# A change to a kernel

A Trainium2 kernel in raw Bass. Each change is traced through the code before it is run; then its result is given, and at the end why.

## The inputs

The reference program's inputs, by name, type and shape:

~~~text
L0_attn_query: float32 [32, 256, 128]
L0_attn_W_qkv: float32 [384, 128]
L0_attn_b_qkv: float32 [384]
L0_attn_W_out: float32 [128, 128]
L0_attn_b_out: float32 [128]
L0_attn_quantum_weights: float32 [4, 8, 8]
L0_attn_photonic_phases: float32 [16, 128]
L0_attn_entanglement_gates: float32 [3, 8, 4]
L0_attn_superposition_logits: float32 [4]
L0_ffn_w_gate: int32 [384, 128]
L0_ffn_w_up: int32 [384, 128]
L0_ffn_w_down: int32 [128, 384]
L1_attn_Wq: float32 [128, 128]
L1_attn_Wk: float32 [128, 128]
L1_attn_Wv: float32 [128, 128]
L1_attn_Wo: float32 [128, 128]
L1_ffn_Wg: float32 [8, 128]
L1_ffn_W1: float32 [8, 128, 512]
L1_ffn_b1: float32 [8, 512]
L1_ffn_W2: float32 [8, 512, 128]
L1_ffn_b2: float32 [8, 128]
~~~

## The kernel

This version passes the check below. Parts that the changes do not touch are left out, as marked.

~~~python
from contextlib import ExitStack
import concourse.bass as bass
from concourse import mybir
F32 = mybir.dt.float32
BF16 = mybir.dt.bfloat16
U32 = mybir.dt.uint32
I32 = mybir.dt.int32
ALU = mybir.AluOpType
ACT = mybir.ActivationFunctionType
AX = mybir.AxisListType.X
P = 128
T = 2
E = 128
NH, HD = 8, 16
NC = 4
DEPTH = 3
GW = (NH - 1) * HD
HID = 384
NCH = HID // P
H1N, DK = 16, 8
NPAIR = H1N // 2
NX, CAP, FF = 8, 64, 512
NF = FF // P
GRP = 8
EPS = 1e-5
SIGN = 0x80000000
MASKED = 1e30
SEQ = [h for r in (0, 2, 1, 3) for h in range(r, 16, 4)]
TWO_PI = 6.283185307179586
PI_HALF = TWO_PI / 4
TURN_HI = 6.28125
TURN_LO = TWO_PI - TURN_HI
ROUND = 12582912.0
ARENA = 30464
DVE_A_STEPS = 15
DVE_C_STEPS = 19
DVE_B_STEPS = 12
DVE_D_STEPS = 8
POOL_START = "A7"
ACT_START = "A3S1A3"
PE_START = "S2A1S1A1S1"
DVE_START = "S1A2S5A2S2A2S1A2S1A2S1A2S1A2S1A2S1A1S1"
POOL_ORDER = "A1C2B1A4C1B1A2C1D1C1D1"
ACT_ORDER = "E7A1E1A1E3A1E5B1E4B1E3C1A1E2B1E3C1E3B1A1E2C1E6A1E1B1D1C1D1C1D2"
PE_ORDER = "E4A1E1A1E6B1E4B1E7B1E2B1E3C1E1C1E1C1E1C1D1C1D1C1D1C2D2C2"
DVE_ORDER = "C1A1C1A1C1B1C1E1B1E1C2A1E1C1A1C1E1C2E1C2A1C1E1A1C1B1C1B1A1C1E1A1C2B1C1B1C1E1B1A1C1A1C2B2A2C2A1D2C2D3C1A2C2D2A1D2A1C1"
def build(nc, A, out):
    x_in = A["L0_attn_query"]
    B = x_in.shape[0]
    ROWS = min(P, B * NX)
    HALVES = B * NX // ROWS
    NG = B // GRP
    assert B % GRP == 0 and ROWS * HALVES == B * NX
    ctx = ExitStack()
    with ctx:
        def sb(name, shape, dt=F32):
            return ctx.enter_context(nc.sbuf_tensor(name, shape, dt))
        def psum(name, shape, dt=F32):
            return ctx.enter_context(nc.psum_tensor(name, shape, dt))
        sems = {}
        def S(name):
            if name not in sems:
                sems[name] = ctx.enter_context(nc.semaphore(name))
            return sems[name]
        arena = sb("arena", [P, ARENA])
        def carver(at=None):
            at = [0] if at is None else list(at)
            def carve(name, shape, dt=F32):
                n = 1
                for s in shape[1:]:
                    n *= s
                words = n if dt != BF16 else n // 2
                a = arena[0:shape[0], at[0]:at[0] + words]
                at[0] += words
                assert at[0] <= ARENA, (name, at[0])
                if dt != F32:
                    a = a.bitcast(dt)
                names = "abcde"[:len(shape) - 1]
                return a if len(shape) == 2 else a.rearrange(
                    f"p ({' '.join(names)}) -> p {' '.join(names)}", **dict(zip(names, shape[1:])))
            carve.at = at
            return carve
        first, third = carver(), carver()
        x3_d = nc.dram_tensor("x3_scratch", (B, T * P, E), F32, kind="Internal").ap()
        xn4_d = nc.dram_tensor("xn4_scratch", (B, T * P, E), F32, kind="Internal").ap()
        w_qkv_t = sb("w_qkv_t", [P, 3 * E])
        w_out_t = sb("w_out_t", [P, NC, E])
# ... lines 88 to 93 left out
        w1 = sb("w1", [P, NX, FF])
# ... lines 95 to 100 left out
        ident = sb("ident", [P, P])
# ... lines 102 to 121 left out
        NWP = 3
# ... lines 123 to 177 left out
        x3 = sb("x3", [P, T, E])
# ... lines 179 to 197 left out
        r_sum = first("r_sum", [P, T])
        r_inv = first("r_inv", [P, T])
        gate_p_all = sb("gate_p_all", [P, T, B * NX])
        x_rows = [third(f"x_rows_{i}", [P, NX, E]) for i in range(4)]
        x_sel = third("x_sel", [P, NX, GRP, CAP])
        g_rows = third("g_rows", [P, HALVES, 256])
        g_left = third("g_left", [P, HALVES, 256])
        g_val = third("g_val", [P, HALVES, CAP])
        g_at = third("g_at", [P, HALVES, CAP], U32)
        g_twice = third("g_twice", [P, HALVES, 2, 2 * CAP])
        b2_all = third("b2_all", [P, NX, E])
        token_ids = third("token_ids", [P, T * P])
        row_of_batch = third("row_of_batch", [P, B // 2, NX // 2, 2])
        chosen_row = third("chosen_row", [P, B // 2 * NX], U32)
        spread_at = third("spread_at", [P, B // 2 * NX])
        spread_gate = third("spread_gate", [P, B // 2 * NX])
        h_act = third("h_act", [P, 2, NF, GRP * CAP])
        y_exp = third("y_exp", [P, NX // 2, GRP // 2, 2, E])
        x3_pair = [third(f"x3_pair_{i}", [P, 2, T, E]) for i in range(2)]
        y_out = [third(f"y_out_{i}", [P, 2, T, E]) for i in range(2)]
        spread = third("spread", [P, GRP // 2, 2, NX // 2, T * P])
        raw = start("raw", [P, 384])
        raw_bias = start("raw_bias", [P, 3])
        raw_out = start("raw_out", [P, 128])
# ... lines 222 to 233 left out
        pa = psum("pa", [P, T, 512])
        pb = psum("pb", [P, 512])
        pc = psum("pc", [P, 512])
        pd = psum("pd", [P, 4, 512])
        def chain(sem, steps):
            n = [0]
            def link(eng, b, ins):
                n[0] += 1
                k = n[0]
                ins.then_inc(S(sem), 1)
                yield
                eng.wait_ge(S(sem), b * steps + k)
            return link, n
        def setup_sync(sp):
            def load(dst, src, name="w_in"):
                sp.dma_start(dst, src, allow_slow_non_contiguous=True).then_inc(S(name), 16)
            flat = lambda a, n: A[n].rearrange(a)
            load(raw[:, 0:384].rearrange("p (c e) -> p c e", c=3), A["L0_attn_W_qkv"].rearrange("(c p) e -> p c e", p=P), "qkv_in")
# ... lines 252 to 261 left out
        W_IN = 9 * 16
        def setup_scalar_dma(act):
            def load(dst, src):
                act.dma_start(dst, src, allow_slow_non_contiguous=True).then_inc(S("row_in"), 16)
            flat = lambda a, n: A[n].rearrange(a)
            load(row[:, 0:16], flat("a b -> (a b)", "L0_attn_photonic_phases")[0:15 * 129 + 1:129].rearrange("(o n) -> o n", o=1))
            load(row[:, 16:112], flat("a b c -> (a b c)", "L0_attn_entanglement_gates").rearrange("(o n) -> o n", o=1))
            load(row[:, 112:116], flat("a b c -> (a b c)", "L0_attn_quantum_weights")[0:3 * 64 + 1:64].rearrange("(o n) -> o n", o=1))
            load(row[:, 116:120], A["L0_attn_superposition_logits"].rearrange("(o n) -> o n", o=1))
            load(row[:, 120:248], A["L0_attn_b_out"].rearrange("(o n) -> o n", o=1))
        def load_experts(sp):
            sp.dma_start(w1[:, :, :], A["L1_ffn_W1"].rearrange("e h f -> h e f")).then_inc(S("experts_in"), 16)
            sp.dma_start(w2[:, :, :, :], A["L1_ffn_W2"].rearrange("e (c p) h -> p e c h", p=P)).then_inc(S("experts_in"), 16)
            with nc.allow_non_contiguous_dma("4096 single words, once"):
                sp.dma_start(b1[:, :, :], A["L1_ffn_b1"].rearrange("e (c p) -> p e c", p=P)).then_inc(S("experts_in"), 16)
            sp.dma_start(b2_row[:, :], A["L1_ffn_b2"].rearrange("(o e) h -> o (e h)", o=1)).then_inc(S("experts_in"), 16)
        EXPERTS_IN = 4 * 16
        def setup_gpsimd(g):
            def step(ins):
                ins.then_inc(S("pool_setup"), 1)
            step(g.memset(ident[:, :], 0.0))
            step(g.memset(ident_b[:, :], 0.0))
            step(g.memset(mask_qk[:, :, :], 0.0))
            step(g.memset(neg_half[:, :], -0.5))
            step(g.memset(eps_t[:, :], EPS))
            step(g.memset(minus_one[:, :], -1.0))
            g.wait_ge(S("pool_setup"), 6)
            for m in (ident, ident_b):
                step(g.affine_select(out=m[:, :], in_=m[:, :], compare_op=ALU.not_equal, fill=1.0, base=0,
                                     pattern=[[-1, P]], channel_multiplier=1))
            step(g.affine_select(out=mask_qk[:, :, :], in_=mask_qk[:, :, :], compare_op=ALU.is_ge, fill=MASKED, base=0,
                                 pattern=[[0, 2], [-1, P]], channel_multiplier=1))
            g.wait_ge(S("pool_setup"), 9)
        POOL_SETUP = 9
        def setup_vector(v):
            n = [0]
            def link(ins):
                n[0] += 1
                ins.then_inc(S("dve_setup"), 1)
                v.wait_ge(S("dve_setup"), n[0])
# ... lines 302 to 387 left out
        def setup_scalar(act):
            act.wait_ge(S("angles"), 1)
            act.activation(sines, ang, ACT.Sin).then_inc(S("sines"), 1)
            act.activation(tmp[:, 48:52], tmp[:, 44:48], ACT.Exp).then_inc(S("sup_exp"), 1)
            yield
# ... lines 393 to 417 left out
        def norm_scale(g, u, mv, var, rstd, shift, steps, done):
            g.tensor_tensor(var[:, :], mv[:, :, 1], eps_t[:, :], ALU.add).then_inc(S(steps), 1)
            g.tensor_tensor(shift[:, :], mv[:, :, 0], minus_one[:, :], ALU.mult).then_inc(S(steps), 1)
            g.wait_ge(S(steps), 3 * u + 2)
            g.tensor_tensor(rstd[:, :], var[:, :], neg_half[:, 0:2], ALU.pow).then_inc(S(steps), 1)
            g.wait_ge(S(steps), 3 * u + 3)
            g.tensor_tensor(shift[:, :], shift[:, :], rstd[:, :], ALU.mult).then_inc(S(done), 1)
        def norm_apply(act, src, rstd, shift, dst, done):
            for t in range(T):
                act.activation(dst[:, t, :], src[:, t, :], ACT.Identity, scale=rstd[:, t:t + 1], bias=shift[:, t:t + 1])\
                    .then_inc(S(done), 1)
# ... lines 429 to 432 left out
        def vector_a(v, b):
            count_a[0] = 0
            L = lambda ins: link_a(v, b, ins)
# ... lines 436 to 495 left out
        def vector_c(v, b):
            count_c[0] = 0
            L = lambda ins: link_c(v, b, ins)
# ... lines 499 to 558 left out
        def prod4(t, k):
            return prod[:, t, k, :].rearrange("p (i j d) -> p i j d", i=NH, d=HD)
        def over_j(a):
            return heads(a).unsqueeze(2).broadcast_to([P, NH, NH, HD])
        def over_i(a):
            return heads(a).unsqueeze(1).broadcast_to([P, NH, NH, HD])
        ON_POOL = (3, 7)
        def weighted(eng, t, c):
            k = t * NC + c
            return eng.tensor_tensor(wprod[:, k % NWP, :].rearrange("p (j i d) -> p j i d", j=NH, d=HD),
                                     amps[:, c, t, :, :].rearrange("p i j -> p j i").unsqueeze(3).broadcast_to([P, NH, NH, HD]),
                                     v_enc[:, t, :].rearrange("p (j d) -> p j d", d=HD).unsqueeze(2).broadcast_to([P, NH, NH, HD]),
                                     ALU.mult)
        def vector_clip(v, b, t):
            v.wait_ge(S("a_mag"), 2 * b + t + 1)
            yield from link_c(v, b, v.tensor_scalar(mag[:, t, :], mag[:, t, :], 1e-6, 1.0, ALU.max, ALU.min))
            v.scalar_tensor_tensor(clipped[:, t, :].bitcast(U32), pa[:, t, :].bitcast(U32), SIGN,
                                   mag[:, t, :].bitcast(U32), ALU.bitwise_and, ALU.bitwise_or).then_inc(S("a_clip"), 1)
# ... lines 577 to 690 left out
        def vector_norm(v, b, n, src):
            k0 = count_b[0]
            for t in range(T):
                count_b[0] += 1
                v.bn_stats(stats_b[:, t, :], src[:, t, :]).then_inc(S("dve_b"), 1)
            yield
            v.wait_ge(S("dve_b"), b * DVE_B_STEPS + k0 + 2)
            v.memset(spare[:, n:n + 1], 0.0).then_inc(S("dve_b"), 1)
            count_b[0] += 1
            for t in range(T):
                count_b[0] += 1
                v.bn_aggr(mv_b[:, t, :], stats_b[:, t, :]).then_inc(S("dve_b"), 1)
        FFN_PARTS = ((slice(0, 2), slice(0, 2)), (slice(2, 3), slice(0, 1)))
        def vector_b(v, b):
            count_b[0] = 0
            L = lambda ins: link_b(v, b, ins)
# ... lines 707 to 724 left out
        def vector_e(v, b):
            for n in range(NPAIR):
                s = slice(2 * (n % 2), 2 * (n % 2) + 2)
                if n:
                    yield
                v.wait_ge(S("b_s"), NPAIR * b + n + 1)
                v.tensor_reduce(n_max[:, 0, 2 * n:2 * n + 2], pd[:, s, 0:128], AX, ALU.min)
                v.tensor_reduce(n_max[:, 1, 2 * n:2 * n + 2], pd[:, s, 128:384], AX, ALU.min).then_inc(S("b_m"), 1)
            yield
        def vector_d(v, b):
            count_d[0] = 0
            L = lambda ins: link_d(v, b, ins)
# ... lines 737 to 776 left out
        def gpsimd_b(g, b):
            for n in range(2):
                g.wait_ge(S("dve_b"), b * DVE_B_STEPS + (5, 12)[n])
                norm_scale(g, 2 * b + n, mv_b, var_b, rstd_b, shift_b, "b_scale", "b_rstd")
                yield
        def gpsimd_d(g, b):
            g.wait_ge(S("dve_d"), b * DVE_D_STEPS + 6)
            norm_scale(g, b, mv_d, var_d, rstd_d, shift_d, "d_scale", "d_rstd")
            yield
            g.wait_ge(S("b_rinv"), b + 1)
            g.tensor_tensor(gate_p_all[:, :, bass.ds(b * NX, NX)], r_exp[:, :, :],
                            r_inv[:, :].unsqueeze(2).broadcast_to([P, T, NX]), ALU.mult).then_inc(S("b_gate"), 1)
            yield
# ... lines 790 to 823 left out
            def exponents(s):
                n = s // 2
                bank = pd[:, 2 * (n % 2) + s % 2, :]
                if s % 2 == 0:
                    act.wait_ge(S("b_m"), NPAIR * b + n + 1)
                if s >= 3:
                    act.wait_ge(S("b_p_read"), H1N * b + s - 2)
                p = p_raw[:, s % 3, :]
                act.activation(p[:, 0:128], bank[:, 0:128], ACT.Exp, bias=n_max[:, 0, s:s + 1], scale=-1.0)
                act.activation(p[:, 128:384], bank[:, 128:384], ACT.Exp, bias=n_max[:, 1, s:s + 1], scale=-1.0)\
                    .then_inc(S("b_e"), 1)
            def turned(s):
                act.wait_ge(S("b_p_read"), H1N * b + s + 1)
                if s >= 8:
                    act.wait_ge(S("b_pv"), 4 * b + s // 4 - 1)
                act.activation(p_t[:, s % 8, :], pb[:, 0:384], ACT.Copy).then_inc(S("b_pt"), 1)
# ... lines 840 to 910 left out
            def on_diagonal(o):
                return o.rearrange("p (a n) -> p a n", n=P)[:, 0:3:2, :]
# ... lines 913 to 930 left out
            def turn(s):
                pe.wait_ge(S("b_e"), H1N * b + s + 1)
                if s:
                    pe.wait_ge(S("b_pt"), H1N * b + s)
                for j in range(3):
                    mm = pe.transpose(pb[:, j * P:j * P + P], p_raw[:, s % 3, j * P:j * P + P], ident[:, :])
                mm.then_inc(S("b_p_read"), 1)
            def values(q):
                if q == 0:
                    pe.wait_ge(S("b_v"), b + 1)
                pe.wait_ge(S("b_pt"), H1N * b + 4 * q + 4)
                strips = [(SEQ[4 * q + j], p_t[:, (4 * q + j) % 8, :], pc[32 * j:32 * j + 32, q // 2 * 256:q // 2 * 256 + 256])
                          for j in range(4)]
                for h, p, o in strips:
                    pe.matmul(o, v_one[:, 0, h, :], p[:, 0:256], start=(q % 2 == 0), stop=False, skip_group_check=True)
                for h, p, o in strips:
                    mm = pe.matmul(o[:, 128:256], v_one[:, 1, h, :], p[:, 256:384], start=False, stop=(q % 2 == 1),
                                   skip_group_check=True)
                mm.then_inc(S("b_pv"), 1)
# ... lines 950 to 965 left out
        def tensor_d(pe, b):
# ... lines 967 to 972 left out
            pe.transpose(pd[:, 3, 0:128], o_n[:, 0, :], ident[:, :])
            pe.transpose(pd[:, 3, 128:256], o_n[:, 1, :], ident[:, :]).then_inc(S("b_ot"), 1)
            yield
            pe.wait_ge(S("b_ots"), b + 1)
# ... lines 977 to 991 left out
        tiles = lambda a: a.rearrange("(t p) e -> p t e", p=P)
        def load_x(sp, b):
            if not (isinstance(b, int) and b == 0):
                sp.wait_ge(S("a_xn"), 2 * b)
            sp.dma_start(x_land[:, :, :], tiles(x_in[b])).then_inc(S("x_in"), 16)
        def load_x0(sp, b):
            if not (isinstance(b, int) and b == 0):
                sp.wait_ge(S("x1_ready"), b)
            sp.dma_start(x0[:, :, :], tiles(x_in[b])).then_inc(S("x0_in"), 16)
        def sync_d(sp, b):
            sp.wait_ge(S("x3_ready"), b + 1)
            sp.dma_start(tiles(x3_d[b]), x3[:, :, :]).then_inc(S("x3_gone"), 16)
            sp.wait_ge(S("d_xn"), 2 * b + 2)
            sp.dma_start(tiles(xn4_d[b]), xn_d[:, :, :]).then_inc(S("xn4_gone"), 16)
        R = ROWS
        NM = GRP // 2
        PAIRS_FREE = {"c_added": 2, "out_gone_0": 1, "out_gone_1": 1}
        HALF = [slice(h * CAP, h * CAP + CAP) for h in range(2)]
        def half_rows(h):
            return pa[0:R, 1, 0:256] if h == 0 else pb[0:R, 0:256]
        def half_lists(h, kind):
            bank = pa[:, 0, :] if h == 0 else pd[:, 0, :]
            return bank[:, kind * R:kind * R + R]
        def tensor_rows(pe, h):
            pe.wait_ge(S("b_gate"), B // HALVES * (h + 1))
            for t in range(T):
                mm = pe.transpose(half_rows(h)[:, t * P:t * P + P], gate_p_all[:, t, h * R:h * R + R], ident[:, :])
            mm.then_inc(S("rows_turned"), 1)
        def tensor_lists(pe, h):
            pe.wait_ge(S("listed"), 2 * h + 2)
            for kind in range(2):
                mm = pe.transpose(half_lists(h, kind), g_twice[0:R, h, kind, :], ident[0:R, 0:R])
            mm.then_inc(S("lists_turned"), 1)
        def tensor_b2(pe, i):
            if i:
                pe.wait_ge(S("b2_spread"), i)
            mm = pe.matmul(pa[:, 1, :], ones_row[:, :], b2_row[:, i * 512:i * 512 + 512], start=True, stop=True)
            mm.then_inc(S("b2_turned"), 1)
        def vector_b2(v, i):
            v.wait_ge(S("b2_turned"), i + 1)
            v.tensor_copy(b2_all[:, i * 4:i * 4 + 4, :].rearrange("p e h -> p (e h)"), pa[:, 1, :]).then_inc(S("b2_spread"), 1)
        CHOOSE_STEPS = 1 + 3 * (CAP // 8)
        def vector_half(v, h):
            n = [h * CHOOSE_STEPS]
            def link(ins):
                n[0] += 1
                ins.then_inc(S("dve_choose"), 1)
                v.wait_ge(S("dve_choose"), n[0])
            v.wait_ge(S("rows_turned"), h + 1)
            link(v.tensor_copy(g_rows[0:R, h, :], half_rows(h)))
            left = g_rows
            for k in range(CAP // 8):
                yield
                top = slice(8 * k, 8 * k + 8)
                link(v.max(g_val[0:R, h, top], left[0:R, h, :]))
                link(v.max_index(g_at[0:R, h, top], g_val[0:R, h, top], left[0:R, h, :]))
                link(v.match_replace(g_left[0:R, h, :], g_val[0:R, h, top], left[0:R, h, :], -1.0))
                left = g_left
            yield
            for kind, got in enumerate((g_at, g_val)):
                v.tensor_copy(g_twice[0:R, h, kind, :].rearrange("p (b s) -> p b s", b=2),
                              got[0:R, h, :].unsqueeze(1).broadcast_to([R, 2, CAP])).then_inc(S("listed"), 1)
            yield
        CHOSEN = 12
        PAIRS = B // 2 // HALVES
        NUMBERS = 1 + 2 * HALVES
        def vector_lists(v, h):
            v.wait_ge(S("numbers"), NUMBERS)
            v.wait_ge(S("lists_turned"), h + 1)
            cols = slice(h * R // 2, h * R // 2 + R // 2)
            pairs_of = slice(h * PAIRS, h * PAIRS + PAIRS)
            lists = [half_lists(h, kind).rearrange("p (m b r q) -> p m b r q", b=2, r=NX // 2, q=2) for kind in range(2)]
            rows_to = chosen_row[:, cols].rearrange("p (m r q) -> p m r q", r=NX // 2, q=2)
            for side in range(2):
                for q in range(2):
                    v.tensor_tensor(rows_to[HALF[side], :, :, q], lists[0][HALF[side], :, side ^ q, :, q],
                                    row_of_batch[HALF[side], pairs_of, :, q], ALU.add).then_inc(S("chosen"), 1)
            for kind, dst in enumerate((spread_at, spread_gate)):
                to = dst[:, cols].rearrange("p (m b r) -> p m b r", b=2, r=NX // 2)
                for side in range(2):
                    for b in range(2):
                        v.tensor_copy(to[HALF[side], :, b, :], lists[kind][HALF[side], :, b, :, side ^ b]).then_inc(S("chosen"), 1)
        def gpsimd_numbers(gp):
            gp.wait_ge(S("x1_ready"), B)
            gp.iota(token_ids[:, :], [[1, T * P]], base=0, channel_multiplier=0, allow_small_or_imprecise_dtypes=True)\
                .then_inc(S("numbers"), 1)
            for h in range(HALVES):
                for side in range(2):
                    gp.wait_ge(S("numbers"), 2 * h + side + 1)
                    gp.iota(row_of_batch[HALF[side], h * PAIRS:h * PAIRS + PAIRS, :, :],
                            [[2 * T * P, PAIRS], [0, NX // 2], [T * P * (1 - 2 * side), 2]],
                            base=(2 * PAIRS * h + side) * T * P, channel_multiplier=0, allow_small_or_imprecise_dtypes=True).then_inc(S("numbers"), 1)
            gp.wait_ge(S("numbers"), NUMBERS)
        def gpsimd_gather(gp, k):
            g, m = divmod(k, NM)
            if k >= NM:
                gp.wait_ge(S("c_turned"), 2 * (k - NM) + 2)
            h = k // PAIRS
            if k % PAIRS == 0:
                gp.wait_ge(S("chosen"), CHOSEN * (h + 1))
                gp.wait_ge(S("xn4_gone"), 32 * PAIRS * (h + 1) + 1)
            written = xn4_d[0:2 * PAIRS * (h + 1)]
            for e in range(NX):
                c = k * NX + e
                gp.indirect_dma_start(x_rows[m][:, e, :], None, written.rearrange("b n e -> (b n) e"),
                                      bass.IndirectOffsetOnAxis(ap=chosen_row[:, c:c + 1], axis=0)).then_inc(S(f"c_rows_in_{m}"), 16)
        def row_bank(g, m, i):
            return pa[:, i, :] if g == 0 or m % 2 else pd[:, 2 + i, :]
        def tensor_turn(pe, g, m):
            pe.wait_ge(S(f"c_rows_in_{m}"), 16 * NX * g + 16 * NX)
            back = 1 if g == 0 else 2
            for i in range(2):
                if m >= back:
                    pe.wait_ge(S("c_xsel"), GRP * g + 2 * (m - back) + i + 1)
                for e in range(4):
                    mm = pe.transpose(row_bank(g, m, i)[:, e * P:e * P + P], x_rows[m][:, 4 * i + e, :], ident[:, :])
                mm.then_inc(S("c_turned"), 1)
        def scalar_turn(act, g, m):
            for i in range(2):
                act.wait_ge(S("c_turned"), GRP * g + 2 * m + i + 1)
                act.activation(x_sel[:, 4 * i:4 * i + 4, 2 * m:2 * m + 2, :].rearrange("p e b s -> p e (b s)"),
                               row_bank(g, m, i).rearrange("p (e n) -> p e n", e=4), ACT.Copy).then_inc(S("c_xsel"), 1)
        def pairs(d, g, m):
            flat = d.rearrange("b (t p) e -> p (b t) e", p=P)
            return flat[:, g * (GRP * T) + m * 2 * T:g * (GRP * T) + m * 2 * T + 2 * T, :]
        def load_x3(sp, g, m):
            sp.wait_ge(S("c_added"), g * NM + m + 1)
            sp.dma_start(x3_pair[m % 2].rearrange("p b t e -> p (b t) e"), pairs(x3_d, g, m)).then_inc(S(f"c_x3_in_{m % 2}"), 16)
        def store_out(sp, g, m):
            sp.wait_ge(S("c_added"), g * NM + m + 3)
            sp.dma_start(pairs(out, g, m), y_out[m % 2].rearrange("p b t e -> p (b t) e")).then_inc(S(f"out_gone_{m % 2}"), 16)
        def sync_experts(sp, g):
            load_x3(sp, g, 0)
            load_x3(sp, g, 1)
            for m in range(NM):
                store_out(sp, g, m)
                if m + 2 < NM:
                    load_x3(sp, g, m + 2)
        def vector_spread(v, g, m):
            k = g * NM + m
            if k >= NM:
                v.wait_ge(S("c_scattered"), k - NM + 1)
            for b in range(2):
                for r in range(NX // 2):
                    c = k * NX + b * (NX // 2) + r
                    ins = v.tensor_scalar(spread[:, m, b, r, :], token_ids[:, :], spread_at[:, c:c + 1], spread_gate[:, c:c + 1],
                                          ALU.is_equal, ALU.mult)
            ins.then_inc(S("c_spread"), 1)
        def vector_experts(v, g):
            half = vector_half(v, 1) if g == 0 else iter(())
            if g == 0:
                v.wait_ge(S("chosen"), CHOSEN)
            for e in range(NX):
                if e < NM:
                    vector_spread(v, g, e)
                if 2 <= e < 7:
                    for _ in range(3):
                        next(half, None)
                r, q = divmod(e, 2)
                v.wait_ge(S("c_y"), NX * g + e + 1)
                for side in range(2):
                    y = v.tensor_tensor(y_exp[HALF[side], r, :, side ^ q, :],
                                        pa[HALF[side], e % 2, :].rearrange("p (m n) -> p m n", m=NM),
                                        b2_all[HALF[side], e, :].unsqueeze(1).broadcast_to([CAP, NM, E]), ALU.add)
                y.then_inc(S("c_yexp"), 1)
            assert next(half, None) is None
            if g == 0:
                vector_lists(v, 1)
            for m in range(NM):
                v.wait_ge(S(f"c_x3_in_{m % 2}"), 16 * (NM // 2 * g + m // 2) + 16)
                v.wait_ge(S("c_scattered"), NM * g + m + 1)
                v.wait_ge(S(f"out_gone_{m % 2}"), 16 * (NM // 2 * g + m // 2) + 1)
                for b, bank in enumerate(banks(m)):
                    y = v.tensor_tensor(y_out[m % 2][:, b, :, :].rearrange("p t e -> p (t e)"),
                                        x3_pair[m % 2][:, b, :, :].rearrange("p t e -> p (t e)"), bank[:, 0:256], ALU.add)
                y.then_inc(S("c_added"), 1)
        def banks(m):
            return (pc, pb) if m % 2 == 0 else (pd[:, 0, :], pd[:, 1, :])
        def scalar_experts(act, g):
            for e in range(NX):
                for f in range(NF):
                    act.wait_ge(S("c_h"), NX * NF * g + NF * e + f + 1)
                    if f == 0 and e >= 2:
                        act.wait_ge(S("c_y"), NX * g + e - 1)
                    act.activation(h_act[:, e % 2, f, :], pd[:, f, :], ACT.Gelu_apprx_tanh, bias=b1[:, e, f:f + 1])\
                        .then_inc(S("c_gelu"), 1)
            if g < NG - 1:
                for m in range(NM):
                    scalar_turn(act, g + 1, m)
        def tensor_experts(pe, g):
            pe.wait_ge(S("c_xsel"), GRP * g + GRP)
            pe.wait_ge(S("c_added"), NM * g + 2)
            def up(e):
                for f in range(NF):
                    if g == 0 and e == 0 and f == 3:
                        pe.wait_ge(S("b_roff"), B)
                    if e:
                        pe.wait_ge(S("c_gelu"), NX * NF * g + NF * (e - 1) + f + 1)
                    pe.matmul(pd[:, f, :], w1[:, e, f * P:f * P + P], x_sel[:, e, :, :].rearrange("p b s -> p (b s)"),
                              start=True, stop=True).then_inc(S("c_h"), 1)
            def down(e):
                pe.wait_ge(S("c_gelu"), NX * NF * g + NF * e + NF)
                if e >= 2:
                    pe.wait_ge(S("c_yexp"), NX * g + e - 1)
                for m in range(NM):
                    o = pa[:, e % 2, m * E:m * E + E]
                    for f in range(NF):
                        mm = pe.matmul(o, h_act[:, e % 2, f, m * P:m * P + P], w2[:, e, f, :], start=(f == 0), stop=(f == NF - 1))
                mm.then_inc(S("c_y"), 1)
            for e in range(NX + 1):
                if e < NX:
                    up(e)
                if g == 0 and e == 1:
                    pe.wait_ge(S("b_pt"), H1N * B)
                    tensor_rows(pe, 1)
                if e:
                    down(e - 1)
            if g == 0:
                tensor_lists(pe, 1)
            if g < NG - 1:
                for m in range(NM):
                    if m == 1:
                        pe.wait_ge(S("c_yexp"), NX * g + NX)
                    tensor_turn(pe, g + 1, m)
            pe.wait_ge(S("c_yexp"), NX * g + NX)
            pe.wait_ge(S("c_spread"), NM * g + NM)
            for m in range(NM):
                pe.wait_ge(S("c_added"), NM * g + m + 1)
                if g == 0 and m == 1:
                    pe.wait_ge(S("chosen"), 2 * CHOSEN)
                for t in range(T):
                    for r in range(NX // 2):
                        for b, bank in enumerate(banks(m)):
                            mm = pe.matmul(bank[:, t * E:t * E + E], spread[:, m, b, r, t * P:t * P + P],
                                           y_exp[:, r, m, b, :], start=(r == 0), stop=(r == NX // 2 - 1))
                mm.then_inc(S("c_scattered"), 1)
        def tensor_first_rows(pe):
            pe.wait_ge(S("x1_ready"), B)
            pe.wait_ge(S("experts_in"), EXPERTS_IN)
            tensor_rows(pe, 0)
            pe.wait_ge(S("dve_choose"), 1)
        def tensor_first_lists(pe):
            pe.wait_ge(S("x2_ready"), B)
            tensor_lists(pe, 0)
            for i in range(2):
                tensor_b2(pe, i)
        def vector_first_lists(v):
            vector_lists(v, 0)
            for i in range(2):
                vector_b2(v, i)
        def spaced(eng, turn, steps):
            for m in range(NM):
                for _ in range(steps[m]):
                    yield
                turn(eng, 0, m)
        def pieces_of(order):
            runs = order.replace("A", " A").replace("B", " B").replace("C", " C").replace("D", " D").replace("E", " E").replace("S", " S").split()
            return "".join(r[0] * int(r[1:]) for r in runs)
        def together(eng, stages, at, order):
            run = {s: stages[s](eng, at[s]) for s in at if s in stages}
            for s in pieces_of(order):
                if s in run:
                    next(run[s])
            assert all(next(r, "end") == "end" for r in run.values())
        def beside(eng, stages, at, order, extra, stage):
            run = {s: stages[s](eng, at[s]) for s in at if s in stages}
            for s in pieces_of(order):
                if s in run:
                    next(run[s])
                    if s == stage:
                        next(extra, None)
            assert all(next(r, "end") == "end" for r in run.values())
            for _ in extra:
                pass
        def sequences(eng, order, **stages):
            together(eng, stages, {"A": 1, "C": 0}, order)
            together(eng, stages, {"A": 2, "C": 1, "B": 0}, order)
            together(eng, stages, {"A": 3, "C": 2, "B": 1, "E": 0, "D": 0}, order)
            with eng.Fori(4, B) as b:
                together(eng, stages, {"A": b, "C": b - 1, "B": b - 2, "E": b - 3, "D": b - 3}, order)
            together(eng, stages, {"C": B - 1, "B": B - 2, "E": B - 3, "D": B - 3}, order)
        LAST_BUT_ONE = {"B": B - 1, "E": B - 2, "D": B - 2}
        LAST = {"E": B - 1, "D": B - 1}
        block = ctx.enter_context(nc.Block())
        @block.sync
        def _(sp):
            load_x(sp, 0)
            setup_sync(sp)
            load_x(sp, 1)
            load_x0(sp, 0)
            load_experts(sp)
            load_x(sp, 2)
            load_x0(sp, 1)
            load_x(sp, 3)
            load_x0(sp, 2)
            with sp.Fori(3, B - 1) as b:
                load_x(sp, b + 1)
                sync_d(sp, b - 3)
                load_x0(sp, b)
            sync_d(sp, B - 4)
            load_x0(sp, B - 1)
            for k in range(3):
                sync_d(sp, B - 3 + k)
            sp.wait_ge(S("x3_gone"), 16 * B + 1)
            sp.wait_ge(S("xn4_gone"), 16 * B + 1)
            sp.wait_ge(S("b_gate"), B)
            for g in range(NG):
                sync_experts(sp, g)
            for i in range(2):
                sp.wait_ge(S(f"out_gone_{i}"), 16 * (NM // 2) * NG + 1)
        @block.gpsimd
        def _(g):
            setup_gpsimd(g)
            together(g, {"A": gpsimd_a}, {"A": 0, "S": 0}, POOL_START)
            stages = dict(A=gpsimd_a, C=gpsimd_c, B=gpsimd_b, D=gpsimd_d)
            sequences(g, POOL_ORDER, **stages)
            gpsimd_numbers(g)
            together(g, stages, LAST_BUT_ONE, POOL_ORDER)
            for k in range(NM):
                gpsimd_gather(g, k)
            together(g, stages, LAST, POOL_ORDER)
            for k in range(NM, NG * NM):
                gpsimd_gather(g, k)
        @block.scalar
        def _(act):
            setup_scalar_dma(act)
            act.wait_ge(S("pool_setup"), POOL_SETUP)
            together(act, {"A": scalar_a, "S": lambda act, b: setup_scalar(act)}, {"A": 0, "S": 0}, ACT_START)
            stages = dict(A=scalar_a, C=scalar_c, B=scalar_b, E=scalar_e, D=scalar_d)
            sequences(act, ACT_ORDER, **stages)
            together(act, stages, LAST_BUT_ONE, ACT_ORDER)
            beside(act, stages, LAST, ACT_ORDER, spaced(act, scalar_turn, (19, 8, 8, 99)), "E")
            act.wait_ge(S("experts_in"), EXPERTS_IN)
            for g in range(NG):
                scalar_experts(act, g)
        @block.tensor
        def _(pe):
            together(pe, {"A": tensor_a, "S": lambda pe, b: setup_tensor(pe)}, {"A": 0, "S": 0}, PE_START)
            stages = dict(A=tensor_a, C=tensor_c, B=tensor_b, E=tensor_e, D=tensor_d)
            sequences(pe, PE_ORDER, **stages)
            tensor_first_rows(pe)
            together(pe, stages, LAST_BUT_ONE, PE_ORDER)
            tensor_first_lists(pe)
            beside(pe, stages, LAST, PE_ORDER, spaced(pe, tensor_turn, (9, 7, 7, 99)), "E")
            for g in range(NG):
                tensor_experts(pe, g)
        @block.vector
        def _(v):
            for name in ("x3_gone", "xn4_gone"):
                v.sem_inc(S(name), 1)
            for name, count in PAIRS_FREE.items():
                v.sem_inc(S(name), count)
            v.wait_ge(S("pool_setup"), POOL_SETUP)
            together(v, {"A": vector_a, "S": lambda v, b: setup_vector(v)}, {"A": 0, "S": 0}, DVE_START)
            stages = dict(A=vector_a, C=vector_c, B=vector_b, E=vector_e, D=vector_d)
            sequences(v, DVE_ORDER, **stages)
            first_half = vector_half(v, 0)
            next(first_half)
            beside(v, stages, LAST_BUT_ONE, DVE_ORDER, first_half, "E")
            vector_first_lists(v)
            together(v, stages, LAST, DVE_ORDER)
            for g in range(NG):
                vector_experts(v, g)
_INS = ["L0_attn_query", "L0_attn_W_qkv", "L0_attn_b_qkv", "L0_attn_W_out", "L0_attn_b_out",
# ... lines 1356 to 1359 left out
def kernel(**inputs):
# ... lines 1361 to 1366 left out
    for name in _INS:
        a = _np.ascontiguousarray(inputs[name])
        arrays[f"in_{name}"] = a
        args[name] = nc.dram_tensor(f"in_{name}", a.shape, _mybir.dt.from_np(a.dtype), kind="ExternalInput").ap()
    shape = inputs["L0_attn_query"].shape
    out = nc.dram_tensor("out_x", shape, _mybir.dt.float32, kind="ExternalOutput").ap()
# ... lines 1373 to 1376 left out
~~~

## The check

Each version is built for the chip and then run in the instruction-level simulator with its race detector on. The run must end, and the outputs must be finite and agree with the reference within bounds. A version can fail by a data race, a semaphore race, a deadlock, NaN or inf, wrong values, a read of memory that it has not written, or a refusal by the build. The simulator fills memory that was never written with NaN and refuses most reads of bytes that still belong to an earlier tile. The race detector takes semaphore waits and drains, with what follows from them, as order. Queue order serves between TensorE's matmuls and transposes, except in the row-tile case below; on another engine it does not order a compute instruction's write after an earlier compute instruction's read, whatever the distance. It also counts as data races, when nothing orders them, two engines on one PSUM bank and 32-partition quadrant, reads included; two matmuls from different row tiles of one tiling mode into one bank and quadrant; and two Pool instructions in which different Q7 cores both read or both write the same 16 partitions, the cores being counted from each operand's start partition. A wait on an engine's compute instruction covers its earlier compute instructions. Most reads of SBUF or PSUM bytes last written under another tensor's name are refused, padding included.

## Change 1, to the kernel above

~~~diff
--- before.py
+++ after.py
@@ -81,7 +81,6 @@
             carve.at = at
             return carve
         first, third = carver(), carver()
-        x3_d = nc.dram_tensor("x3_scratch", (B, T * P, E), F32, kind="Internal").ap()
         xn4_d = nc.dram_tensor("xn4_scratch", (B, T * P, E), F32, kind="Internal").ap()
         w_qkv_t = sb("w_qkv_t", [P, 3 * E])
         w_out_t = sb("w_out_t", [P, NC, E])
@@ -198,24 +197,22 @@
         r_sum = first("r_sum", [P, T])
         r_inv = first("r_inv", [P, T])
         gate_p_all = sb("gate_p_all", [P, T, B * NX])
+        KEPT = 4
+        NM = GRP // 2
         x_rows = [third(f"x_rows_{i}", [P, NX, E]) for i in range(4)]
-        x_sel = third("x_sel", [P, NX, GRP, CAP])
+        x_sel = [third("x_sel_0", [P, NX, GRP, CAP])]
         g_rows = third("g_rows", [P, HALVES, 256])
         g_left = third("g_left", [P, HALVES, 256])
         g_val = third("g_val", [P, HALVES, CAP])
         g_at = third("g_at", [P, HALVES, CAP], U32)
         g_twice = third("g_twice", [P, HALVES, 2, 2 * CAP])
         b2_all = third("b2_all", [P, NX, E])
-        token_ids = third("token_ids", [P, T * P])
         row_of_batch = third("row_of_batch", [P, B // 2, NX // 2, 2])
         chosen_row = third("chosen_row", [P, B // 2 * NX], U32)
-        spread_at = third("spread_at", [P, B // 2 * NX])
-        spread_gate = third("spread_gate", [P, B // 2 * NX])
+        chosen_gate = third("chosen_gate", [P, B // 2 * NX])
         h_act = third("h_act", [P, 2, NF, GRP * CAP])
-        y_exp = third("y_exp", [P, NX // 2, GRP // 2, 2, E])
-        x3_pair = [third(f"x3_pair_{i}", [P, 2, T, E]) for i in range(2)]
-        y_out = [third(f"y_out_{i}", [P, 2, T, E]) for i in range(2)]
-        spread = third("spread", [P, GRP // 2, 2, NX // 2, T * P])
+        x_sel.append(third("x_sel_1", [P, NX, GRP, CAP]))
+        y_exp = third("y_exp", [P, KEPT, NM, E])
         raw = start("raw", [P, 384])
         raw_bias = start("raw_bias", [P, 3])
         raw_out = start("raw_out", [P, 128])
@@ -1000,17 +997,15 @@
             sp.dma_start(x0[:, :, :], tiles(x_in[b])).then_inc(S("x0_in"), 16)
         def sync_d(sp, b):
             sp.wait_ge(S("x3_ready"), b + 1)
-            sp.dma_start(tiles(x3_d[b]), x3[:, :, :]).then_inc(S("x3_gone"), 16)
+            sp.dma_start(tiles(out[b]), x3[:, :, :]).then_inc(S("x3_gone"), 16)
             sp.wait_ge(S("d_xn"), 2 * b + 2)
             sp.dma_start(tiles(xn4_d[b]), xn_d[:, :, :]).then_inc(S("xn4_gone"), 16)
         R = ROWS
-        NM = GRP // 2
-        PAIRS_FREE = {"c_added": 2, "out_gone_0": 1, "out_gone_1": 1}
         HALF = [slice(h * CAP, h * CAP + CAP) for h in range(2)]
         def half_rows(h):
             return pa[0:R, 1, 0:256] if h == 0 else pb[0:R, 0:256]
         def half_lists(h, kind):
-            bank = pa[:, 0, :] if h == 0 else pd[:, 0, :]
+            bank = pa[:, 0, :] if h == 0 else pc[:, :]
             return bank[:, kind * R:kind * R + R]
         def tensor_rows(pe, h):
             pe.wait_ge(S("b_gate"), B // HALVES * (h + 1))
@@ -1052,9 +1047,9 @@
                 v.tensor_copy(g_twice[0:R, h, kind, :].rearrange("p (b s) -> p b s", b=2),
                               got[0:R, h, :].unsqueeze(1).broadcast_to([R, 2, CAP])).then_inc(S("listed"), 1)
             yield
-        CHOSEN = 12
+        CHOSEN = 8
         PAIRS = B // 2 // HALVES
-        NUMBERS = 1 + 2 * HALVES
+        NUMBERS = 2 * HALVES
         def vector_lists(v, h):
             v.wait_ge(S("numbers"), NUMBERS)
             v.wait_ge(S("lists_turned"), h + 1)
@@ -1066,18 +1061,16 @@
                 for q in range(2):
                     v.tensor_tensor(rows_to[HALF[side], :, :, q], lists[0][HALF[side], :, side ^ q, :, q],
                                     row_of_batch[HALF[side], pairs_of, :, q], ALU.add).then_inc(S("chosen"), 1)
-            for kind, dst in enumerate((spread_at, spread_gate)):
-                to = dst[:, cols].rearrange("p (m b r) -> p m b r", b=2, r=NX // 2)
-                for side in range(2):
-                    for b in range(2):
-                        v.tensor_copy(to[HALF[side], :, b, :], lists[kind][HALF[side], :, b, :, side ^ b]).then_inc(S("chosen"), 1)
+            gates_to = chosen_gate[:, cols].rearrange("p (m r q) -> p m r q", r=NX // 2, q=2)
+            for side in range(2):
+                for q in range(2):
+                    v.tensor_copy(gates_to[HALF[side], :, :, q], lists[1][HALF[side], :, side ^ q, :, q]).then_inc(S("chosen"), 1)
         def gpsimd_numbers(gp):
             gp.wait_ge(S("x1_ready"), B)
-            gp.iota(token_ids[:, :], [[1, T * P]], base=0, channel_multiplier=0, allow_small_or_imprecise_dtypes=True)\
-                .then_inc(S("numbers"), 1)
             for h in range(HALVES):
                 for side in range(2):
-                    gp.wait_ge(S("numbers"), 2 * h + side + 1)
+                    if 2 * h + side:
+                        gp.wait_ge(S("numbers"), 2 * h + side)
                     gp.iota(row_of_batch[HALF[side], h * PAIRS:h * PAIRS + PAIRS, :, :],
                             [[2 * T * P, PAIRS], [0, NX // 2], [T * P * (1 - 2 * side), 2]],
                             base=(2 * PAIRS * h + side) * T * P, channel_multiplier=0, allow_small_or_imprecise_dtypes=True).then_inc(S("numbers"), 1)
@@ -1095,104 +1088,87 @@
                 c = k * NX + e
                 gp.indirect_dma_start(x_rows[m][:, e, :], None, written.rearrange("b n e -> (b n) e"),
                                       bass.IndirectOffsetOnAxis(ap=chosen_row[:, c:c + 1], axis=0)).then_inc(S(f"c_rows_in_{m}"), 16)
-        def row_bank(g, m, i):
-            return pa[:, i, :] if g == 0 or m % 2 else pd[:, 2 + i, :]
+        def gpsimd_add(gp, g, e):
+            gp.wait_ge(S("c_yexp"), NX * g + e + 1)
+            for m in range(NM):
+                if e:
+                    gp.wait_ge(S(f"c_put_{m}"), 16 * (NX * g + e))
+                c = (g * NM + m) * NX + e
+                gp.indirect_dma_start(out.rearrange("b n e -> (b n) e"), bass.IndirectOffsetOnAxis(ap=chosen_row[:, c:c + 1], axis=0),
+                                      y_exp[:, e % KEPT, m, :], None, compute_op=ALU.add).then_inc(S(f"c_put_{m}"), 16)
+        def gpsimd_experts(gp, g):
+            for e in range(NX):
+                if e < NM and g < NG - 1:
+                    gpsimd_gather(gp, (g + 1) * NM + e)
+                if g == 0 and e == 0:
+                    gp.wait_ge(S("x3_gone"), 16 * B + 1)
+                gpsimd_add(gp, g, e)
+        def row_bank(g, i):
+            return pa[:, i, :] if g == 0 else (pb, pc)[i][:, :]
         def tensor_turn(pe, g, m):
             pe.wait_ge(S(f"c_rows_in_{m}"), 16 * NX * g + 16 * NX)
-            back = 1 if g == 0 else 2
             for i in range(2):
-                if m >= back:
-                    pe.wait_ge(S("c_xsel"), GRP * g + 2 * (m - back) + i + 1)
+                if m:
+                    pe.wait_ge(S("c_xsel"), GRP * g + 2 * (m - 1) + i + 1)
                 for e in range(4):
-                    mm = pe.transpose(row_bank(g, m, i)[:, e * P:e * P + P], x_rows[m][:, 4 * i + e, :], ident[:, :])
+                    mm = pe.transpose(row_bank(g, i)[:, e * P:e * P + P], x_rows[m][:, 4 * i + e, :], ident[:, :])
                 mm.then_inc(S("c_turned"), 1)
         def scalar_turn(act, g, m):
             for i in range(2):
                 act.wait_ge(S("c_turned"), GRP * g + 2 * m + i + 1)
-                act.activation(x_sel[:, 4 * i:4 * i + 4, 2 * m:2 * m + 2, :].rearrange("p e b s -> p e (b s)"),
-                               row_bank(g, m, i).rearrange("p (e n) -> p e n", e=4), ACT.Copy).then_inc(S("c_xsel"), 1)
-        def pairs(d, g, m):
-            flat = d.rearrange("b (t p) e -> p (b t) e", p=P)
-            return flat[:, g * (GRP * T) + m * 2 * T:g * (GRP * T) + m * 2 * T + 2 * T, :]
-        def load_x3(sp, g, m):
-            sp.wait_ge(S("c_added"), g * NM + m + 1)
-            sp.dma_start(x3_pair[m % 2].rearrange("p b t e -> p (b t) e"), pairs(x3_d, g, m)).then_inc(S(f"c_x3_in_{m % 2}"), 16)
-        def store_out(sp, g, m):
-            sp.wait_ge(S("c_added"), g * NM + m + 3)
-            sp.dma_start(pairs(out, g, m), y_out[m % 2].rearrange("p b t e -> p (b t) e")).then_inc(S(f"out_gone_{m % 2}"), 16)
-        def sync_experts(sp, g):
-            load_x3(sp, g, 0)
-            load_x3(sp, g, 1)
-            for m in range(NM):
-                store_out(sp, g, m)
-                if m + 2 < NM:
-                    load_x3(sp, g, m + 2)
-        def vector_spread(v, g, m):
-            k = g * NM + m
-            if k >= NM:
-                v.wait_ge(S("c_scattered"), k - NM + 1)
-            for b in range(2):
-                for r in range(NX // 2):
-                    c = k * NX + b * (NX // 2) + r
-                    ins = v.tensor_scalar(spread[:, m, b, r, :], token_ids[:, :], spread_at[:, c:c + 1], spread_gate[:, c:c + 1],
-                                          ALU.is_equal, ALU.mult)
-            ins.then_inc(S("c_spread"), 1)
+                act.activation(x_sel[g % 2][:, 4 * i:4 * i + 4, 2 * m:2 * m + 2, :].rearrange("p e b s -> p e (b s)"),
+                               row_bank(g, i).rearrange("p (e n) -> p e n", e=4), ACT.Copy).then_inc(S("c_xsel"), 1)
         def vector_experts(v, g):
             half = vector_half(v, 1) if g == 0 else iter(())
             if g == 0:
                 v.wait_ge(S("chosen"), CHOSEN)
+            if g == 1:
+                vector_lists(v, 1)
+                v.wait_ge(S("chosen"), 2 * CHOSEN)
+            gates_of = chosen_gate[:, :].rearrange("p (k e) -> p k e", e=NX)[:, g * NM:g * NM + NM, :]
             for e in range(NX):
-                if e < NM:
-                    vector_spread(v, g, e)
+                n = NX * g + e
                 if 2 <= e < 7:
                     for _ in range(3):
                         next(half, None)
-                r, q = divmod(e, 2)
-                v.wait_ge(S("c_y"), NX * g + e + 1)
-                for side in range(2):
-                    y = v.tensor_tensor(y_exp[HALF[side], r, :, side ^ q, :],
-                                        pa[HALF[side], e % 2, :].rearrange("p (m n) -> p m n", m=NM),
-                                        b2_all[HALF[side], e, :].unsqueeze(1).broadcast_to([CAP, NM, E]), ALU.add)
-                y.then_inc(S("c_yexp"), 1)
+                if n >= KEPT:
+                    for m in range(NM):
+                        v.wait_ge(S(f"c_put_{m}"), 16 * (n - KEPT + 1))
+                y = y_exp[:, e % KEPT, :, :]
+                v.wait_ge(S("c_y"), n + 1)
+                v.tensor_tensor(y, pa[:, e % 2, :].rearrange("p (m n) -> p m n", m=NM),
+                                b2_all[:, e, :].unsqueeze(1).broadcast_to([P, NM, E]), ALU.add).then_inc(S("c_plus"), 1)
+                v.wait_ge(S("c_plus"), n + 1)
+                v.tensor_tensor(y, y, gates_of[:, :, e].unsqueeze(2).broadcast_to([P, NM, E]), ALU.mult).then_inc(S("c_yexp"), 1)
             assert next(half, None) is None
-            if g == 0:
-                vector_lists(v, 1)
-            for m in range(NM):
-                v.wait_ge(S(f"c_x3_in_{m % 2}"), 16 * (NM // 2 * g + m // 2) + 16)
-                v.wait_ge(S("c_scattered"), NM * g + m + 1)
-                v.wait_ge(S(f"out_gone_{m % 2}"), 16 * (NM // 2 * g + m // 2) + 1)
-                for b, bank in enumerate(banks(m)):
-                    y = v.tensor_tensor(y_out[m % 2][:, b, :, :].rearrange("p t e -> p (t e)"),
-                                        x3_pair[m % 2][:, b, :, :].rearrange("p t e -> p (t e)"), bank[:, 0:256], ALU.add)
-                y.then_inc(S("c_added"), 1)
-        def banks(m):
-            return (pc, pb) if m % 2 == 0 else (pd[:, 0, :], pd[:, 1, :])
         def scalar_experts(act, g):
             for e in range(NX):
+                n = NX * g + e
                 for f in range(NF):
-                    act.wait_ge(S("c_h"), NX * NF * g + NF * e + f + 1)
-                    if f == 0 and e >= 2:
-                        act.wait_ge(S("c_y"), NX * g + e - 1)
+                    act.wait_ge(S("c_h"), NF * n + f + 1)
+                    if f == 0 and n >= 2:
+                        act.wait_ge(S("c_y"), n - 1)
                     act.activation(h_act[:, e % 2, f, :], pd[:, f, :], ACT.Gelu_apprx_tanh, bias=b1[:, e, f:f + 1])\
                         .then_inc(S("c_gelu"), 1)
-            if g < NG - 1:
-                for m in range(NM):
-                    scalar_turn(act, g + 1, m)
+                if e >= NX - NM and g < NG - 1:
+                    scalar_turn(act, g + 1, e - (NX - NM))
         def tensor_experts(pe, g):
             pe.wait_ge(S("c_xsel"), GRP * g + GRP)
-            pe.wait_ge(S("c_added"), NM * g + 2)
+            if g == 1:
+                tensor_lists(pe, 1)
             def up(e):
                 for f in range(NF):
                     if g == 0 and e == 0 and f == 3:
                         pe.wait_ge(S("b_roff"), B)
                     if e:
                         pe.wait_ge(S("c_gelu"), NX * NF * g + NF * (e - 1) + f + 1)
-                    pe.matmul(pd[:, f, :], w1[:, e, f * P:f * P + P], x_sel[:, e, :, :].rearrange("p b s -> p (b s)"),
+                    pe.matmul(pd[:, f, :], w1[:, e, f * P:f * P + P], x_sel[g % 2][:, e, :, :].rearrange("p b s -> p (b s)"),
                               start=True, stop=True).then_inc(S("c_h"), 1)
             def down(e):
-                pe.wait_ge(S("c_gelu"), NX * NF * g + NF * e + NF)
-                if e >= 2:
-                    pe.wait_ge(S("c_yexp"), NX * g + e - 1)
+                n = NX * g + e
+                pe.wait_ge(S("c_gelu"), NF * n + NF)
+                if n >= 2:
+                    pe.wait_ge(S("c_plus"), n - 1)
                 for m in range(NM):
                     o = pa[:, e % 2, m * E:m * E + E]
                     for f in range(NF):
@@ -1204,27 +1180,14 @@
                 if g == 0 and e == 1:
                     pe.wait_ge(S("b_pt"), H1N * B)
                     tensor_rows(pe, 1)
+                if NX - NM <= e < NX and g < NG - 1:
+                    if g == 0 and e == NX - NM:
+                        pe.wait_ge(S("dve_choose"), CHOOSE_STEPS + 1)
+                    if g == 1 and e == NX - NM:
+                        pe.wait_ge(S("chosen"), 2 * CHOSEN)
+                    tensor_turn(pe, g + 1, e - (NX - NM))
                 if e:
                     down(e - 1)
-            if g == 0:
-                tensor_lists(pe, 1)
-            if g < NG - 1:
-                for m in range(NM):
-                    if m == 1:
-                        pe.wait_ge(S("c_yexp"), NX * g + NX)
-                    tensor_turn(pe, g + 1, m)
-            pe.wait_ge(S("c_yexp"), NX * g + NX)
-            pe.wait_ge(S("c_spread"), NM * g + NM)
-            for m in range(NM):
-                pe.wait_ge(S("c_added"), NM * g + m + 1)
-                if g == 0 and m == 1:
-                    pe.wait_ge(S("chosen"), 2 * CHOSEN)
-                for t in range(T):
-                    for r in range(NX // 2):
-                        for b, bank in enumerate(banks(m)):
-                            mm = pe.matmul(bank[:, t * E:t * E + E], spread[:, m, b, r, t * P:t * P + P],
-                                           y_exp[:, r, m, b, :], start=(r == 0), stop=(r == NX // 2 - 1))
-                mm.then_inc(S("c_scattered"), 1)
         def tensor_first_rows(pe):
             pe.wait_ge(S("x1_ready"), B)
             pe.wait_ge(S("experts_in"), EXPERTS_IN)
@@ -1294,11 +1257,8 @@
                 sync_d(sp, B - 3 + k)
             sp.wait_ge(S("x3_gone"), 16 * B + 1)
             sp.wait_ge(S("xn4_gone"), 16 * B + 1)
-            sp.wait_ge(S("b_gate"), B)
-            for g in range(NG):
-                sync_experts(sp, g)
-            for i in range(2):
-                sp.wait_ge(S(f"out_gone_{i}"), 16 * (NM // 2) * NG + 1)
+            for m in range(NM):
+                sp.wait_ge(S(f"c_put_{m}"), 16 * NX * NG)
         @block.gpsimd
         def _(g):
             setup_gpsimd(g)
@@ -1310,8 +1270,8 @@
             for k in range(NM):
                 gpsimd_gather(g, k)
             together(g, stages, LAST, POOL_ORDER)
-            for k in range(NM, NG * NM):
-                gpsimd_gather(g, k)
+            for k in range(NG):
+                gpsimd_experts(g, k)
         @block.scalar
         def _(act):
             setup_scalar_dma(act)
@@ -1339,8 +1299,6 @@
         def _(v):
             for name in ("x3_gone", "xn4_gone"):
                 v.sem_inc(S(name), 1)
-            for name, count in PAIRS_FREE.items():
-                v.sem_inc(S(name), count)
             v.wait_ge(S("pool_setup"), POOL_SETUP)
             together(v, {"A": vector_a, "S": lambda v, b: setup_vector(v)}, {"A": 0, "S": 0}, DVE_START)
             stages = dict(A=vector_a, C=vector_c, B=vector_b, E=vector_e, D=vector_d)
~~~

### Trace

1. Hunks in order.
 - `x3_d` goes.
 - Arena: `x_sel` becomes two tiles. `token_ids`, `spread*`, `x3_pair` and `y_out` go. `chosen_gate` is new, and `y_exp` becomes `[P, KEPT=4, NM=4, E]`.
 - `sync_d` stores x3 into `out[b]`.
 - `half_lists(1)` moves from pd bank 0 to `pc`.
 - `CHOSEN` goes 12→8, and `NUMBERS` loses the token iota.
 - `vector_lists` fills `chosen_gate` in the layout of `chosen_row`.
 - New `gpsimd_add` and `gpsimd_experts` make accumulating scatters into `out`, with semaphores `c_put_0..3`.
 - `row_bank` becomes pa for g=0 and pb/pc later. Turns move into the expert loop.
 - The vector expert work becomes add, then gate multiply (`c_plus`, `c_yexp`).
 - The scatter matmuls and the `c_added`, `c_scattered`, `c_spread` and `out_gone` semaphores go.
 - The sync tail waits on `c_put_m`.

2. Sizes. Two halves with `ROWS` 128 give B=32, NG=4, NM=4, PAIRS=8. Third-region words: x_rows 4096, x_sel_0 to 8192, the g_ tiles to 9984, b2_all to 11008, row_of_batch 11136, chosen_row 11264, chosen_gate 11392, h_act 15488, x_sel_1 19584, y_exp 21632. The limit is 30464, so it fits. What the `first` region holds under y_exp is left out. The first y_exp write follows `c_y` 1, which follows `tensor_rows(pe, 1)` and so its `b_gate` wait of 32. No fault shows in the printed lines.

3. Counts. `chosen`: 4 row adds plus 4 gate copies make 8, matching `CHOSEN = 8`. `numbers`: 2 halves × 2 sides make 4, matching `NUMBERS`. The iota waits are 1, 2, 3 before the second to fourth, then 4. These agree.

4. Are the gate and the row of one column the same token? For column e=2r+q, rows use `lists[0][HALF[side], :, side ^ q, :, q]` and gates use `lists[1]` with the same indices. `row_of_batch` gives batch q on side 0 and 1-q on side 1, which is side^q. The add uses `c = (g * NM + m) * NX + e`, the gather's own column. Values match, and indices within one DMA are 64 distinct tokens of each of two batches.

5. PSUM pa. `down(n)` waits `c_plus` ≥ n-1 for n≥2. The last reader of pa[e%2] is the add of expert n-2, which makes the count n-1. At n=8 it waits 7, covering expert 6. At n=0, `c_xsel` 8 covers the scalar reads of turned rows. Closed.

6. PSUM pb. `tensor_rows(pe, 1)` writes pb after `b_pt`. Vector copies it as `dve_choose` 26, since CHOOSE_STEPS is 25. The turn of group 1 at e=4 waits `CHOOSE_STEPS + 1` = 26. Vector makes that copy at its e=2, which needs `c_y` 2 from `down(1)`, issued at PE's e=2. No cycle. `vector_half` ends at its eleventh `next` and 15 are given, so the assert holds.

7. PSUM pc. Lists of half 1 are written at the start of `tensor_experts(1)`, after `c_xsel` 16, so the scalar reads of group 1's turns are finished. Vector reads them in `vector_lists(v, 1)`. PE's next write, the turn at g=1 e=4, waits `chosen` 16. Closed. For pd at e=0 of a later group, `down(7)` already waited for all earlier gelus.

8. x_sel and x_rows. Group g+1 writes `x_sel[(g+1)%2]`, last read by `up` of group g-1. Scalar has passed `c_h` of group g by then, and PE's earlier matmuls are covered. Gather k waits `c_turned` ≥ 2(k-4)+2, so x_rows[m] has been read. `h_act` at n≥2 waits `c_y` n-1, covering its reader. Closed.

9. Deadlock? At g=0, gather 4+e follows add e-1, needing `c_yexp` e at most, while the turn wanting it comes at PE's e+4. At g=1, gather 8 waits `chosen` 16, which needs `lists_turned` 2, which needs `c_xsel` 16 from gathers 4..7, issued earlier in `gpsimd_experts(0)`. Vector at n waits for the add of n-4 only. No cycle.

10. `out`: x3 stores finish before the first add through `gp.wait_ge(S("x3_gone"), 16 * B + 1)`, with the +1 from vector. Per m, adds of one group are chained by `if e: gp.wait_ge(S(f"c_put_{m}"), 16 * (NX * g + e))`. Different m touch different batches, so the actual rows are disjoint. However, each DMA names the whole `out` as its target. Whether the detector takes rows or the whole pattern is not printed, although `written = xn4_d[0:2 * PAIRS * (h + 1)]` narrows a gather's pattern. By bytes there is no conflict; by whole pattern there would be. This stays open.

11. `c_put_m` at a group boundary. Is each wait met by only one set of increments? The chain wait stands under `if e:`. Add n=7 (g=0, e=7) is issued after `c_put_m` ≥ 112 and takes the count to 128. Add n=8 (g=1, e=0) has no `c_put` wait. It follows gather 8 (`c_turned`, `chosen`, `xn4_gone`) and `c_yexp` ≥ 9. Vector's n=8 waits only `c_put_m` ≥ 16·5 = 80, so none of these needs add 7 to be complete. Adds 7 and 8 can therefore be in flight together on one semaphore.

12. Which wait falls there? Vector at n waits `16 * (n - KEPT + 1)`. At n=11 (g=1, e=3) this is 128, meant to say that add 7 has finished reading y_exp slot 3. The count is 112 after add 6. Increments of add 7 and add 8 can both supply the next 16: either one alone, or parts of each. Order on the Pool queue does not settle this wait, since the Trainium skill's DMA page says nothing orders DMAs across the 16 engines and that two in-flight DMAs sharing a semaphore can satisfy a wait before the earlier has landed.

13. Does something later restore the order? Add 9 waits 16·9 = 144, which orders adds 9 onward after both, but vector at n=11 does not wait on add 9. Its other waits are `c_put` 112 at n=10, then `c_y` 12. PE's `down(3)` of group 1 waits `c_plus` 10. None of them makes the wait of 128 follow add 7. So the wait of 128 can be met by add 8. The same occurs at n=19 (256) and n=27 (384).

14. Remaining `c_put` waits: inside a group each add waits for the former one, so n=4..10 meet one increment each. Sync's final 16·8·4 = 512 is the full total. Operands: the accumulating f32 scatter is issued from Pool, which the Trainium skill's DMA page requires for accumulate. Vector's add has one PSUM input.

15. Weighing. Buffers, banks, counts and values close. The boundary wait at n=11 has two possible suppliers on every build, because the missing order is structural. The whole-tensor scatter in step 10 could be reported earlier as a data race, but by bytes it is none. The likeliest forecast is a semaphore race on `c_put_m`.

Verdict before the run: it fails with a semaphore race (chance of passing: 25 in 100).

### Result

The version failed with a semaphore race.

~~~text
SemaphoreRace: DVE (I-6810) waits for semaphore $111 c_put_0 >= 128, which can be met by Pool (I-829) (incremented it to 128) and also by Pool (I-829) (incremented it to 128), Pool (I-872) (incremented it to 144), Pool (I-911) (incremented it to 160): on hardware the wait may pass after either.
~~~

## Trying a fix

Steps 11 and 12 found this: I-829 is add 7 (to 128) and I-872 add 8 (to 144) on `c_put_0`; I-6810 is the vector wait at n=11. `if e:` leaves add 8 unchained; the repair can order it after add 7, likewise at 256 and 384.

~~~diff
--- before.py
+++ after.py
@@ -1092,5 +1092,5 @@
             gp.wait_ge(S("c_yexp"), NX * g + e + 1)
             for m in range(NM):
-                if e:
+                if NX * g + e:
                     gp.wait_ge(S(f"c_put_{m}"), 16 * (NX * g + e))
                 c = (g * NM + m) * NX + e
~~~

Add 8 now waits for 128 on its own semaphore, so its increments come after those that the vector wait counts; 256 and 384 close alike, for every m. The new wait needs only an add already issued, so no cycle arises. No count or space changes. The remaining risk is step 10: unordered scatters of different m into the whole of `out`, or a later fault that the early stop hid. Chance of passing: 83 in 100.

The patched version passed the check.

The run confirms the missing link at the group boundary: with `if NX * g + e:` the patched version passes (it was not run on a chip). The patch cures the fault and keeps the change. It gives up the overlap of the last scatter of one group with the first of the next for the same m. The thresholds 256 and 384 are mended by the same line, not tested alone. The scatters of different m stay unordered, and the check did not object.

## Why change 1 failed

Where DMAs share a completion semaphore, a wait that is to show one of them done is safe only if each DMA increment that it did not count is ordered after the wait, or after the increments that it counted. The Trainium skill's DMA page gives the ground: a shared count can be filled by two DMAs in flight.

Before the change, `y_exp` was read by matmuls, and `v.wait_ge(S("c_scattered"), NM * g + m + 1)` held vector back before its next group.

On a chip the wait of 128 could pass early too: the 16 engines finish independently, so the count could reach 128 while add 7 still reads slot 3. Not run on a chip.

The trace in hindsight. The forecast was right, and steps 11 to 13 decided it. Step 12 goes too far in one phrase, "either one alone", and step 13's "can be met by add 8" holds only in part: each engine's increment is a strongly ordered write, so on a chip add 8's increment on an engine comes after add 7's there. The early count is a mixture, with some engines done with both adds and another still in add 7, which is enough for the fault. Step 10 left open whether the detector takes the whole `out` pattern of each scatter; the patched version keeps those scatters and was not reported. Step 2 took B=32 and two halves; the failing wait needs only a second group, while the threshold 256 needs three groups and 384 needs four.

To carry over. When DMAs that share a completion semaphore are chained by a wait inside a group, check the first DMA of the next group too: unless it is ordered after the increments of the previous group's last DMA, or after the wait that counts them, a threshold meant for that last DMA can be met in part by the new one.
